# A change to a kernel

A Trainium2 kernel in raw Bass. Each change is traced through the code before it is run; then its result is given, and at the end why.

## The inputs

The reference program's inputs, by name, type and shape:

~~~text
x: float32 [4, 256, 128]
ctx_512: float32 [4, 256, 64]
L0_attn_in_w_cls: float32 [384, 128]
L0_attn_in_b_cls: float32 [384]
L0_attn_out_w_cls: float32 [128, 128]
L0_attn_out_b_cls: float32 [128]
L0_attn_in_w_loc: float32 [384, 128]
L0_attn_in_b_loc: float32 [384]
L0_attn_out_w_loc: float32 [128, 128]
L0_attn_out_b_loc: float32 [128]
L0_xattn_Wk: float32 [128, 128]
L0_xattn_bk: float32 [128]
L0_xattn_Wq: float32 [128, 128]
L0_xattn_bq: float32 [128]
L0_xattn_Wv: float32 [128, 128]
L0_xattn_bv: float32 [128]
L0_xattn_Wck: float32 [64, 128]
L0_xattn_bck: float32 [128]
L0_xattn_Wcq: float32 [128, 128]
L0_xattn_bcq: float32 [128]
L0_xattn_Wcv: float32 [64, 128]
L0_xattn_bcv: float32 [128]
L0_xattn_Wp: float32 [128, 128]
L0_xattn_bp: float32 [128]
L0_ffn_norm_weight: float32 [128]
L0_ffn_router_weight: float32 [16, 128]
L0_ffn_router_bias: float32 [16]
L0_ffn_fc1_weight: float32 [16, 512, 128]
L0_ffn_fc1_bias: float32 [16, 512]
L0_ffn_fc2_weight: float32 [16, 128, 512]
L0_ffn_fc2_bias: float32 [16, 128]
L1_attn_w_ln_z: float32 [128, 128]
L1_attn_b_ln_z: float32 [128]
L1_attn_w_dt: float32 [128, 128]
L1_attn_b_dt: float32 [128]
L1_attn_w_y: float32 [128, 128]
L1_attn_b_y: float32 [128]
L1_attn_w_yact: float32 [128, 128]
L1_attn_b_yact: float32 [128]
L1_attn_h0: float32 [128]
L1_attn_w_fc: float32 [512, 128]
L1_attn_b_fc: float32 [512]
L1_attn_w_fcact: float32 [512, 128]
L1_attn_b_fcact: float32 [512]
L1_attn_w_out: float32 [128, 512]
L1_attn_b_out: float32 [128]
L1_attn_g_sio: float32 [128]
L1_attn_g_ffn: float32 [128]
L1_xattn_Wq: float32 [128, 128]
L1_xattn_bq: float32 [128]
L1_xattn_Wk: float32 [64, 128]
L1_xattn_bk: float32 [128]
L1_xattn_Wv: float32 [64, 128]
L1_xattn_bv: float32 [128]
L1_xattn_Wo: float32 [128, 128]
L1_xattn_bo: float32 [128]
L1_ffn_Wr: float32 [128, 8]
L1_ffn_W1: float32 [8, 128, 192]
L1_ffn_W2: float32 [8, 192, 128]
L1_ffn_W3: float32 [8, 128, 192]
~~~

## The kernel

This version passes the check below. Parts that the changes do not touch are left out, as marked.

~~~python
import concourse.bass as bass
from concourse import mybir
from collections import namedtuple
from contextlib import ExitStack
F32 = mybir.dt.float32
BF16 = mybir.dt.bfloat16
U32 = mybir.dt.uint32
ALU = mybir.AluOpType
ACT = mybir.ActivationFunctionType
AX = mybir.AxisListType
BATCH, SEQ, D = 4, 256, 128
CTX_D = 64
HEADS, HD = 16, 8
WIN = 16
P = 128
TILES = BATCH * SEQ // P
TOK = BATCH * SEQ
QT = SEQ // P
E0, F0 = 16, 512
CAP = TOK // E0
PAIRS = E0 // 2
FT = F0 // P
# ... lines 23 to 27 left out
TAKEN = -3e38
# ... lines 29 to 42 left out
HALF = HEADS // 2
# ... lines 44 to 47 left out
LW = P + WIN
# ... lines 49 to 69 left out
def memory(nc, ctx):
# ... lines 71 to 76 left out
    m.dve_done, m.dve_count = ctx.enter_context(nc.semaphore("dve_done")), [0]
    def sb(name, shape, dt=F32):
        return ctx.enter_context(nc.sbuf_tensor(name, shape, dt))
    m.sb = sb
    m.bank = [ctx.enter_context(nc.psum_tensor(f"bank{i}", [P, 512], F32)) for i in range(8)]
# ... lines 82 to 89 left out
    m.xT = [sb(f"xT{i}", [P, TOK]) for i in range(2)]
    m.ctxT = sb("ctxT", [CTX_D, TOK])
    m.xres = sb("xres", [P, TILES, D])
# ... lines 93 to 104 left out
    m.ident = sb("ident", [P, P])
    m.identb = sb("identb", [P, P], BF16)
# ... lines 107 to 111 left out
    m.qk32 = [sb(f"qk32_{i}", [P, 2 * SEQ]) for i in range(2)]
# ... lines 113 to 119 left out
    m.hid = sb("hid", [P, 2, 512])
# ... lines 121 to 135 left out
def row(m, name):
    return m.rows[:, ROWS.index(name), :]
# ... lines 138 to 149 left out
def chain(engine, sem, count=None):
    count = [0] if count is None else count
    def link(ins):
        count[0] += 1
        ins.then_inc(sem, 1)
        engine.wait_ge(sem, count[0])
    return link
class ClassToken:
    def __init__(self, nc, m, dram, ctx):
        self.nc, self.m, self.dram = nc, m, dram
        def sem(n):
            m.stage_sems.append(nc.alloc_semaphore("pre_" + n))
            return m.stage_sems[-1]
        sb = lambda n, s, d=F32: ctx.enter_context(nc.sbuf_tensor("pre_" + n, s, d))
        self.in_w, self.in_x, self.in_c, self.in_rows, self.in_res = sem("in_w"), sem("in_x"), sem("in_c"), sem("in_rows"), sem("in_res")
        self.act_count = [0]
        self.const, self.achain, self.halves, self.rest = sem("const"), sem("achain"), sem("halves"), sem("rest")
# ... lines 167 to 169 left out
        self.uses = [(slot, "cls", i) for i, slot in enumerate(S_CLS[2:])]
# ... lines 171 to 182 left out
    def sync(self, sp, slot):
        m, dram = self.m, self.dram
# ... lines 185 to 197 left out
        if slot in S_LOADS:
# ... lines 199 to 210 left out
    def gpsimd(self, pool, slot):
# ... lines 212 to 223 left out
        def select(t, keep, fill, base, cm, pattern):
            step(g.affine_select(out=t, in_=t, compare_op=keep, fill=fill, base=base,
                                 pattern=pattern, channel_multiplier=cm))
# ... lines 227 to 259 left out
    def tensor(self, pe, slot):
        m, t, B = self.m, self.nc.tensor, self.m.bank
# ... lines 262 to 265 left out
        if slot == S_CLS[0]:
            t.matmul(B[3][:, 0:BATCH], w128(m, "cls_q"), m.xT[0][:, 0:TOK:SEQ], start=True, stop=True).then_inc(self.s_q, 1)
# ... lines 268 to 273 left out
        if slot == S_CLS[1]:
            pe.wait_ge(self.const, self.constants)
            pe.wait_ge(self.s_ke, 2)
            pe.wait_ge(self.s_qe, 1)
            for b in range(BATCH):
                t.matmul(B[3 + b // 2][0:HEADS, (b % 2) * SEQ:(b % 2 + 1) * SEQ], self.qblk[:, b, :],
                         self.kc[:, b * SEQ:(b + 1) * SEQ], start=True, stop=True).then_inc(self.s_sc, 1)
            pe.wait_ge(self.s_ve, 2)
        if slot == S_CLS[2]:
            pe.wait_ge(self.halves, len(H128) + len(H64))
            pe.wait_ge(self.m1_read, self.m1_no["cls", 0])
# ... lines 285 to 288 left out
            ins.then_inc(self.m1_full, 1)
        if slot == S_CLS[3]:
            pe.wait_ge(self.m1_read, self.m1_no["cls", 1])
# ... lines 292 to 295 left out
            ins.then_inc(self.m1_full, 1)
        if slot == S_CLS[4]:
            pe.wait_ge(self.m1_read, self.m1_no["cls", 2])
# ... lines 299 to 301 left out
            ins.then_inc(self.m1_full, 1)
    def scalar(self, act, slot):
        m, s, B = self.m, self.nc.scalar, self.m.bank
        link = chain(act, self.achain, self.act_count)
# ... lines 306 to 308 left out
        if slot == S_CLS[0] + 1:
            act.wait_ge(self.s_q, 1)
            link(s.activation(self.q4[:, :], B[3][:, 0:BATCH], ACT.Identity, bias=scol(m, "cls_q"), scale=SCALE))
            for c in range(2):
                act.wait_ge(self.s_k, c + 1)
                s.activation(self.kc[:, 512 * c:512 * c + 512], B[c][:, :], ACT.Identity,
                             bias=col(m, "cls_k")).then_inc(self.s_ke, 1)
        if slot == S_CLS[1] + 5:
            act.wait_ge(self.s_nm, 1)
            for b in range(BATCH):
                link(s.activation(self.pc[:, b, :], B[3 + b // 2][0:HEADS, (b % 2) * SEQ:(b % 2 + 1) * SEQ], ACT.Exp,
                                  bias=self.negm[:, b:b + 1], accum_out=self.den[:, b:b + 1]))
            s.copy(self.rd[:, :], self.den[:, :]).then_inc(self.s_ex, 1)
    def vector(self, dve, slot):
        m, v, B = self.m, self.nc.vector, self.m.bank
        link = chain(dve, m.dve_done, m.dve_count)
# ... lines 325 to 330 left out
        if slot == S_CLS[0] + 1:
            for name in H128[2:]:
                v.tensor_copy(half_dim_head(h128(m, name)), dim_half_head(w128(m, name))).then_inc(self.halves, 1)
            dve.wait_ge(self.const, 8)
            dve.wait_ge(self.achain, 2)
            v.tensor_tensor(self.qblk[:, :, :], self.hmask[:, :].unsqueeze(1).broadcast_to([P, BATCH, HEADS]),
                            self.q4[:, :].unsqueeze(2).broadcast_to([P, BATCH, HEADS]), ALU.mult).then_inc(self.s_qe, 1)
            dve.wait_ge(self.in_rows, 16)
            for c in range(2):
                dve.wait_ge(self.s_v, 4 * c + 4)
                v.tensor_tensor(self.vc[:, 4 * c:4 * c + 4, :], B[2 + 3 * c][:, :].rearrange("p (t e) -> p t e", e=D),
                                row(m, "cls_v").unsqueeze(1).broadcast_to([P, 4, D]), ALU.add).then_inc(self.s_ve, 1)
# ... lines 343 to 351 left out
        if slot == S_CLS[1] + 6:
            dve.wait_ge(self.s_ex, 1)
            link(v.reciprocal(self.negm[:, :], self.rd[:, :]))
            v.tensor_tensor(self.pc[:, :, :], self.pc[:, :, :], self.negm[:, :].unsqueeze(2).broadcast_to([HEADS, BATCH, SEQ]),
                            ALU.mult).then_inc(self.s_pn, 1)
        if slot == S_CLS[2] + 1:
            dve.wait_ge(self.m1_full, self.m1_no["cls", 0] + 1)
            v.tensor_copy(self.pcT[:, :, :], B[7][:, 0:TILES * HEADS].rearrange("p (t h) -> p t h", h=HEADS)).then_inc(self.m1_read, 1)
        if slot == S_CLS[3] + 1:
            dve.wait_ge(self.m1_full, self.m1_no["cls", 1] + 1)
            v.tensor_tensor(self.cx[:, :, :], B[7][:, 0:BATCH * HEADS].rearrange("p (b h) -> p b h", h=HEADS),
                            self.hmask[:, :].unsqueeze(1).broadcast_to([P, BATCH, HEADS]), ALU.mult).then_inc(self.m1_read, 1)
            dve.wait_ge(self.m1_read, self.m1_no["cls", 1] + 1)
            v.tensor_reduce(self.cc[:, :], self.cx[:, :, :], AX.X, ALU.add).then_inc(self.s_cxe, 1)
        if slot == S_CLS[4] + 1:
            dve.wait_ge(self.m1_full, self.m1_no["cls", 2] + 1)
            v.tensor_tensor(m.cls_z[:, :, :], B[7][0:1, :].rearrange("p (b d) -> p b d", d=D),
                            m.x[0][0:1, 0:TILES:QT, :], ALU.add).then_inc(self.m1_read, 1)
            dve.wait_ge(self.m1_read, self.m1_no["cls", 2] + 1)
            link(v.tensor_tensor(m.cls_z[:, :, :], m.cls_z[:, :, :],
                                 row(m, "cls_o")[0:1].unsqueeze(1).broadcast_to([1, BATCH, D]), ALU.add))
# ... lines 373 to 386 left out
S_PARTS = (3, 3, 4, 5, 6, 7)
F_FIRST = 12
S_CLS = (1, 5, 38, 42, 46)
FC_PARTS = 16
S_PICK = 50
S_LOGITS = tuple(16 * n + (FAR, LAST)[n == BATCH - 1].x1t + 2 for n in range(BATCH))
S_WEIGHTS = 16 + FAR.x1t + 5
S_COMB = 98
U_TURN = 10
S_UNITS = range(105, 122, 2)
# ... lines 397 to 404 stand in the diff
    view = parts[:, :, :, :]
    (row, _), (term, _), (half, _), _ = view.ap
    return bass.AP(view.tensor, view.offset + term * a, [[row, P], [term * (b - a) + half, 2], [1, SEQ]])
def stack_rows(m, n, h, side, rows):
    base = P // 2 * (h // HALF)
    return m.stack[n % 4][base:base + rows, h % HALF, side, :]
def keep_warm(nc, m, bank, times):
    for _ in range(times):
        nc.tensor.matmul(bank[:, :], m.identb[:, :], m.causal_qk[:, 0:4, :], start=True, stop=True)
# ... lines 414 to 417 left out
def scaled_variance(nc, out, var, eps):
    return nc.gpsimd.tensor_scalar(out, var, 1.0 + eps, LN_EPS * eps, ALU.mult, ALU.add)
# ... lines 420 to 427 left out
def attention_pipeline(nc, m, jobs, tag, max_banks, side=None, then=None, cleared=False, fill=16, dve_first=False, tight=False):
# ... lines 429 to 438 left out
    B = m.bank
    NMX, NST = max_banks, 5 - max_banks
    MX, ST, PV, M0, M1 = B[0:NMX], B[NMX:5], B[5:6], B[6], B[7]
# ... lines 442 to 456 left out
    for uses in (m0, m1):
        assert len({slot for slot, _, _ in uses}) == len(uses), "two uses of a shared bank in one slot"
    m0_no = {(s, n): i for i, (_, s, n) in enumerate(m0)}
    m1_no = {(s, n): i for i, (_, s, n) in enumerate(m1)}
    with ctx:
        def sem(n):
            m.stage_sems.append(nc.alloc_semaphore(tag + n))
            return m.stage_sems[-1]
        m0_full, m0_read, m1_full, m1_read = sem("m0_full"), sem("m0_read"), sem("m1_full"), sem("m1_read")
# ... lines 466 to 468 left out
        max_mm, max_read, scores, exps, pv_done = sem("max_mm"), sem("max_read"), sem("scores"), sem("exps"), sem("pv_done")
        nm_split, nm_rem, nmT_in = sem("nm_split"), sem("nm_rem"), sem("nmT_in")
        ot_in, y_ready, yT_in, x1_ready, x1T_in = sem("ot_in"), sem("y_ready"), sem("yT_in"), sem("x1_ready"), sem("x1T_in")
        res_ready, var_ready, rstd_ready, veps_ready = sem("res_ready"), sem("var_ready"), sem("rstd_ready"), sem("veps_ready")
        ones_in, kept, kept_dve = sem("ones_in"), sem("kept"), sem("kept_dve")
        window, xs_ready = sem("window"), sem("xs_ready")
        for part in sides:
# ... lines 476 to 491 left out
        def at(slot, offset):
            return start.index(slot - offset) if slot - offset in start else None
        def late(slot, step, more=0):
# ... lines 495 to 519 left out
        def _(sp):
# ... lines 521 to 535 left out
        def _(pool):
            g = nc.gpsimd
            two = [P, 2, SEQ]
            def splitting(n, step):
# ... lines 540 to 544 left out
                src, parts = m.qk32[n % 2][:, :].rearrange("p (c t) -> p c t", c=2), m.qkl[n % 2]
# ... lines 546 to 570 left out
            def keep_window(n, h):
                pool.wait_ge(exps, 16 * n + h + 1)
                part = m.prob[h % 8][:, 0:QT * LW].rearrange("p (k c) -> p k c", k=QT)
                first = part[:, 0, 0:WIN + 1]
                g.affine_select(out=first, in_=first, compare_op=ALU.is_ge, fill=0.0, base=-1,
                                pattern=[[0, WIN + 1]], channel_multiplier=1).then_inc(window, 1)
                pool.wait_ge(window, 2 * windows[0] + 1)
                g.affine_select(out=part, in_=part, compare_op=ALU.is_ge, fill=0.0, base=WIN,
                                pattern=[[-WIN, QT], [1, LW]], channel_multiplier=-1).then_inc(window, 1)
                pool.wait_ge(window, 2 * windows[0] + 2)
                g.affine_select(out=part, in_=part, compare_op=ALU.is_ge, fill=0.0, base=WIN,
                                pattern=[[WIN, QT], [-1, LW]], channel_multiplier=1).then_inc(kept, 1)
                windows[0] += 1
            def keep_past(n, h):
                pool.wait_ge(exps, 16 * n + h + 1)
                part = m.prob[h % 8].rearrange("p (k c) -> p k c", k=2)[:, :, 0:P]
                g.affine_select(out=part, in_=part, compare_op=ALU.is_ge, fill=0.0, base=0,
                                pattern=[[0, 2], [1, P]], channel_multiplier=-1).then_inc(kept, 1)
# ... lines 589 to 615 left out
        def _(pe):
            t = nc.tensor
            for slot in range(slots):
# ... lines 619 to 650 left out
                if n is not None:
# ... lines 652 to 655 left out
                    for k in range(QT):
                        lo = j.b * SEQ + k * P
# ... lines 658 to 737 left out
                for k in range(QT):
                    n, r = inside(slot, S_PV + k)
                    if n is not None and r % 4 == 0:
# ... lines 741 to 757 left out
                        for a, b in zip(cuts, cuts[1:]):
                            for i in range(4):
                                h = 4 * g + i
                                lo = (g // 2) * SEQ
                                ins = t.matmul(PV[n % len(PV)][32 * i:32 * i + 32, lo + a:lo + b],
                                               m.vaug[n % 4][:, k, h, :], m.prob[h % 8][:, o0 + a - q0:o0 + b - q0],
                                               start=(k == 0 and g % 2 == 0), stop=(k == 1 and g % 2 == 1),
                                               skip_group_check=True)
# ... lines 766 to 770 left out
        def _(act):
            s = nc.scalar
            for slot in range(slots):
# ... lines 774 to 776 left out
                if n is not None:
# ... lines 778 to 782 left out
                    s.activation(m.qk32[n % 2][:, SEQ:2 * SEQ], M0[:, SEQ:2 * SEQ], ACT.Identity,
                                 bias=j.cols[1]).then_inc(m0_read, 1)
# ... lines 785 to 831 left out
        def _(dve):
            v = nc.vector
            link = chain(dve, m.dve_done, m.dve_count)
            def split_first():
                src, parts = m.qk32[0][:, :].rearrange("p (c t) -> p c t", c=2), m.qkl[0]
# ... lines 837 to 851 left out
            for slot in range(slots):
# ... lines 853 to 857 left out
                if n is not None:
                    j = jobs[n]
                    dve.wait_ge(m1_full, m1_no["v", n] + 1)
                    if n >= 4:
                        dve.wait_ge(pv_done, 4 * (n - 3))
# ... lines 863 to 868 left out
                    ins.then_inc(m1_read, 1)
                    dve.wait_ge(m1_read, m1_no["v", n] + 1)
                    v.sem_inc(v_in, 1)
# ... lines 872 to 877 left out
                if n is not None:
# ... lines 879 to 893 left out
                    v.sem_inc(y_ready, 1)
                n = late(slot, OUT, 1)
                if n is not None and jobs[n].out:
                    j = jobs[n]
                    o, i = j.out, out_no[n]
                    dve.wait_ge(m1_full, m1_no["a_out", n] + 1)
                    dve.wait_ge(res_ready, i + 1)
                    ts = slice(QT * j.b, QT * j.b + QT)
                    v.tensor_tensor(m.z[:, :, :], M1[:, 0:SEQ].rearrange("p (q d) -> p q d", q=QT),
                                    m.xres[:, ts, :], ALU.add).then_inc(m1_read, 1)
                    dve.wait_ge(m1_read, m1_no["a_out", n] + 1)
# ... lines 905 to 912 left out
                if n is not None and jobs[n].out:
# ... lines 914 to 916 left out
                    if n in scaled:
# ... lines 918 to 920 left out
                        ins.then_inc(xs_ready, 1)
# ... lines 922 to 924 left out
                    ins.then_inc(x1_ready, 1)
                n = at(slot, S_SHIFT - 2)
                if n is not None:
# ... lines 928 to 933 left out
                    v.tensor_tensor(parts[:, :, HEADS:2 * HEADS], x[:, :, :], parts[:, :, 0:HEADS],
                                    ALU.subtract).then_inc(nm_split, 1)
                n, r = inside(slot, S_MAX)
                if n is not None and r < len(jobs[n].units):
# ... lines 938 to 942 left out
                    v.tensor_reduce(m.nmax[n % 2][:, qt, h0:h0 + nh],
                                    MX[c % NMX][:, 0:nh * (k1 - k0)].rearrange("p (h k) -> p h k", h=nh),
                                    AX.X, ALU.max, negate=True).then_inc(max_read, 1)
            if then:
                then.vector_on(dve)
def layer0_attention(nc, m, dram):
    with ExitStack() as ctx:
# ... lines 950 to 952 left out
        for b in range(BATCH):
            j = Job(LOCAL, b, "local", m.xT[0], m.xT[0], P, (h128(m, "loc_q"), h128(m, "loc_k"), w128(m, "loc_v")),
                    (scol(m, "loc_q"), col(m, "loc_k")), row(m, "loc_v"),
                    out=dict(w=w128(m, "loc_o"), bias="loc_o", x=m.x[0], y=m.x[1], xT=m.xT[1], cls=True, wait=None))
            j.out_of = None
            jobs.append(j)
        for b in range(BATCH):
# ... lines 960 to 963 left out
            j = Job(FULL, b, "cross", m.xT[1], m.ctxT, CTX_D, (h128(m, "cross_q"), h64(m, "cross_k"), w64(m, "cross_v")),
                    (scol(m, "cross_q"), col(m, "cross_k")), row(m, "cross_v"), first=True,
                    out=dict(w=w128(m, "self_o"), bias="self_o", x=m.x[1], y=m.x[2], xT=None, cls=False, wait=b + 1))
            j.out_of = b + 1
            jobs.append(j)
        attention_pipeline(nc, m, jobs, "l0_", max_banks=3, side=lambda c: [ClassToken(nc, m, dram, c), choice], then=choice,
                           fill=F_FIRST, tight=True)
def layer1_cross(nc, m, router, last_norm, top2):
    jobs = []
    for b in range(BATCH):
        j = Job(FULL, b, "enc", m.xT[1], m.ctxT, CTX_D, (h128(m, "enc_q"), h64(m, "enc_k"), w64(m, "enc_v")),
                (scol(m, "enc_q"), col(m, "enc_k")), row(m, "enc_v"),
                out=dict(w=w128(m, "enc_o"), bias="enc_o", x=m.x[1], y=m.x[2], xT=m.xT[0], cls=False, wait=None))
# ... lines 977 to 979 left out
def expert_choice(nc, m, dram, ctx, rec):
    part = Core()
    sem = lambda n: m.ctx.enter_context(nc.semaphore("moe_" + n))
    sb = lambda n, s, d=F32: ctx.enter_context(nc.sbuf_tensor("moe_" + n, s, d))
    B = m.bank
    a = m.arena
    bf = lambda lo, n: a[:, lo:lo + n].bitcast(BF16)
    onehot = bf(0, 4096).rearrange("p (t s) -> p t s", t=TILES)
    onehotT = bf(4096, 4096).rearrange("p (r t) -> p r t", r=PAIRS)
    fc2 = a[:, 8192:16384].rearrange("p (e f d) -> p e f d", e=E0, f=FT)
    xn = a[:, 16384:17408].rearrange("p (t d) -> p t d", t=TILES)
# ... lines 991 to 1003 stand in the diff
    inv = sb("inv", [P, TILES])
    gate = sb("gate", [P, TILES, E0])
    pick = sb("pick", [P, TILES, E0])
    grem = sb("grem", [P, TILES, E0])
    gl = sb("gl", [P, TILES, 3, E0], BF16)
    gslot = sb("gslot", [P, PAIRS])
    iota_s = sb("iota_s", [P, CAP], BF16)
    iota_i = sb("iota_i", [P, CAP], mybir.dt.int32)
# ... lines 1012 to 1019 stand in the diff
    hid = [m.hid[:, i, :].rearrange("p (a b c) -> p a b c", a=2, c=CAP) for i in range(2)]
    hact = [m.qk32[i][:, :].rearrange("p (a b c) -> p a b c", a=2, c=CAP) for i in range(2)]
    yg = m.xT[1][:, :].rearrange("p (r d) -> p r d", d=D)
    ygl = bf(17408, 1536).rearrange("p (l r d) -> p l r d", l=3, r=PAIRS)
    r_in, w_in, fc2_in, const, pchain = sem("r_in"), sem("w_in"), sem("fc2_in"), sem("const"), sem("pchain")
    xn_ready, xnT_mm, xnT_in, lg_mm, lg_in = [sem(n) for n in ("xn_ready", "xnT_mm", "xnT_in", "lg_mm", "lg_in")]
    lgT_mm, lgT_in, pos_ready, posT_mm, posT_in, pos_out, slotted = [sem(n) for n in (
        "lgT_mm", "lgT_in", "pos_ready", "posT_mm", "posT_in", "pos_out", "slotted")]
    spread = [sem(f"spread{k}") for k in range(PAIRS // 2)]
    pos_rows = nc.dram_tensor("pos_rows", (E0, TOK), BF16).ap()
    xnl_ready, oh_ready, xe_mm, xe_in, gl_ready, gs_mm, gs_in = [sem(n) for n in (
# ... lines 1031 to 1044 stand in the diff
                sp.dma_start(b2[64 * half:64 * half + 64, :, :], src.to_broadcast([64, PAIRS, D])).then_inc(w_in, 16)
# ... lines 1046 to 1057 stand in the diff
        for k in range(PAIRS // 2):
            sp.wait_ge(spread[k], 64)
        sp.wait_ge(h_mm, PAIRS)
# ... lines 1061 to 1070 stand in the diff
        pool.wait_ge(const, 1)
        link(g.tensor_copy(pmod[:, :], pmod_i[:, :]))
        link(g.tensor_scalar(pm64[:, :], pmod[:, :], float(CAP + 1), -float(CAP), ALU.is_ge, ALU.mult))
# ... lines 1074 to 1091 stand in the diff
        for k in range(4):
            ts = slice(2 * k, 2 * k + 2)
            pool.wait_ge(var_ready, k + 1)
            link(scaled_variance(nc, m.veps[:, ts], m.mv[:, ts, 1], RMS_EPS))
# ... lines 1096 to 1140 stand in the diff
            for c in range(2):
                for l in range(3):
                    ins = t.matmul(B[c][:, :], xnl[:, l, i, :], onehot[:, i, 512 * c:512 * c + 512],
                                   start=(i == 0 and l == 0), stop=(i == TILES - 1 and l == 2))
                if i == TILES - 1:
                    ins.then_inc(xe_mm, 1)
        keep_warm(nc, m, B[7], F_EXPERT)
        pe.wait_ge(xe_in, 2)
        pe.wait_ge(m.fc_loaded, 16 * FC_PARTS)
        pe.wait_ge(fc2_in, 16)
        def second(r):
            pe.wait_ge(h_act, r + 1)
            for f in range(FT):
                for half in range(2):
                    ins = t.matmul(B[4 + r // 4][64 * half:64 * half + 64, (r % 4) * D:(r % 4 + 1) * D],
                                   hact[r % 2][:, half, f, :], fc2[:, 2 * r + half, f, :],
                                   start=(f == 0), stop=(f == FT - 1), skip_group_check=True)
# ... lines 1158 to 1165 left out
        def scatter(c):
            pe.wait_ge(ygl_ready, c + 1)
            for i in range(TILES):
                for r in range(4 * c, 4 * c + 4):
                    for l in range(3):
                        ins = t.matmul(out_rows(i), onehotT[:, r, i * P:(i + 1) * P],
                                       ygl[:, l, r, :], start=False, stop=(r == PAIRS - 1 and l == 2), skip_group_check=True)
                if c == 1:
                    ins.then_inc(out_mm, 1)
        for r in range(PAIRS):
            if r >= 2:
                pe.wait_ge(h_in, r - 1)
            for half in range(2):
                keep_warm(nc, m, B[7], F_EXPERT)
                e = 2 * r + half
                for f in range(FT):
                    o = (half * FT + f) * CAP
                    ins = t.matmul(B[r % 2][:, o:o + CAP], m.fcw[:, e * F0 + f * P:e * F0 + (f + 1) * P],
                                   xeT[:, e * CAP:(e + 1) * CAP], start=True, stop=True)
            ins.then_inc(h_mm, 1)
            if r >= 1:
                second(r - 1)
            if r == 3:
                slot_gates()
        second(PAIRS - 1)
        pe.wait_ge(gs_in, PAIRS)
        pe.wait_ge(slotted, PAIRS)
        for i in range(TILES):
            t.matmul(out_rows(i), m.ident[:, :], x2[:, i, :], start=(i % 2 == 0), stop=False, skip_group_check=True)
# ... lines 1195 to 1231 stand in the diff
            act.wait_ge(xe_mm, c + 1)
            s.copy(xeT[:, 512 * c:512 * c + 512], B[c][:, :]).then_inc(xe_in, 1)
        for r in range(PAIRS):
            act.wait_ge(h_in, r + 1)
            if r >= 2:
# ... lines 1237 to 1270 stand in the diff
                            iota_s[:, :].unsqueeze(1).broadcast_to([P, E0, CAP]),
                            posT[:, i, :].unsqueeze(2).broadcast_to([P, E0, CAP]), ALU.is_equal).then_inc(oh_ready, 1)
        def slots_of(r):
            if r % 2 == 0:
                dve.wait_ge(spread[r // 2], 64)
            v.tensor_scalar(onehotT[:, r, :], onehotT[:, r, :], pmod[:, :], None, ALU.is_equal).then_inc(slotted, 1)
        def bias_in(r):
            dve.wait_ge(h_mm, r + 1)
            if r >= 2:
                dve.wait_ge(h_act, r - 1)
            v.tensor_tensor(hid[r % 2][:, :, :, :].rearrange("p o f c -> p (o f) c"),
                            B[r % 2][:, :].rearrange("p (g c) -> p g c", c=CAP),
                            b1[:, 2 * r:2 * r + 2, :].rearrange("p o f -> p (o f)").unsqueeze(2).broadcast_to([P, 2 * FT, CAP]),
                            ALU.add).then_inc(h_in, 1)
        def softmax():
            dve.wait_ge(ex_in, 1)
            link(v.tensor_reduce(red[:, :], gate[:, :, :], AX.X, ALU.add))
            link(v.reciprocal(inv[:, :], red[:, :]))
            link(v.tensor_tensor(gate[:, :, :], gate[:, :, :], inv[:, :].unsqueeze(2).broadcast_to([P, TILES, E0]), ALU.mult))
            link(v.tensor_scalar(pick[:, :, :], posT[:, :, :], 1.0, None, ALU.is_ge))
            link(v.tensor_tensor(gate[:, :, :], gate[:, :, :], pick[:, :, :], ALU.mult))
        def assigned():
            link(v.tensor_reduce(red[:, :], gate[:, :, :], AX.X, ALU.add))
            link(v.tensor_scalar(inv[:, :], red[:, :], 0.0, None, ALU.is_equal))
# ... lines 1295 to 1297 left out
        def gate_terms():
# ... lines 1299 to 1301 left out
            v.tensor_tensor(gl[:, :, 2, :], grem[:, :, :], gl[:, :, 1, :], ALU.subtract).then_inc(gl_ready, 1)
# ... lines 1303 to 1315 left out
        def y_terms(c):
# ... lines 1317 to 1321 left out
            v.tensor_tensor(ygl[:, 2, rs], rem, ygl[:, 1, rs], ALU.subtract).then_inc(ygl_ready, 1)
# ... lines 1323 to 1351 left out
        def norm_out(k):
# ... lines 1353 to 1356 left out
            if k % 2:
                ins.then_inc(rec.xn_ready, 1)
# ... lines 1359 to 1367 left out
    part.sync, part.gpsimd, part.tensor, part.scalar, part.vector = sync, gpsimd, tensor, scalar, vector
    part.sync_on, part.gpsimd_on, part.tensor_on, part.scalar_on, part.vector_on = sync_on, gpsimd_on, tensor_on, scalar_on, vector_on
    return part
def recurrence(nc, m, dram, ctx):
    part = Core()
    sem = lambda n: m.ctx.enter_context(nc.semaphore("rec_" + n))
    sb = lambda n, s, d=F32: ctx.enter_context(nc.sbuf_tensor("rec_" + n, s, d))
    B = m.bank
    a = m.arena
    x3, xr = m.x[0], m.x[2]
    xnT, xn = m.xT[0], m.x[1]
    zg, fg, og, sg, h, yT = [a[:, 8192 + 1024 * i:9216 + 1024 * i] for i in range(6)]
    hid = [a[:, 14336:16384].rearrange("p (f t) -> p f t", f=FT), a[:, 8192:10240].rearrange("p (f t) -> p f t", f=FT)]
# ... lines 1381 to 1384 left out
    ms_ready, rs_ready, xn_ready, tr_mm, tr_in = [sem(n) for n in ("ms_ready", "rs_ready", "xn_ready", "tr_mm", "tr_in")]
# ... lines 1386 to 1391 left out
    part.xn_ready = xn_ready
    def tiles(c):
# ... lines 1394 to 1396 left out
    def sync_on(sp):
        sp.dma_start(m.fcw[:, 0:4608], dram["last"]).then_inc(m.last_loaded, 16)
    def gpsimd_on(pool):
        g = nc.gpsimd
        def power(c, done, count):
            g.tensor_tensor(m.rstd[:, tiles(c)], m.veps[:, tiles(c)], m.eps[:, 0:1].broadcast_to([P, 4]), ALU.pow).then_inc(done, 1)
            pool.wait_ge(done, count)
        def rows_back():
# ... lines 1405 to 1409 left out
            for c in range(2):
                pool.wait_ge(xn_ready, c + 1)
                g.tensor_tensor(x3[:, tiles(c), :], xn[:, tiles(c), :], m.rstd[:, tiles(c)].unsqueeze(2).broadcast_to([P, 4, D]),
                                ALU.mult).then_inc(scaled_in, 1)
# ... lines 1414 to 1486 left out
    def scalar_on(act):
        s = nc.scalar
        def turned(c, g, count):
            act.wait_ge(tr_mm, count)
            s.activation(xnT[:, cols(c)], B[c][:, :], ACT.Copy, scale=col(m, g)).then_inc(tr_in, 1)
# ... lines 1492 to 1521 left out
    def vector_on(dve):
        v = nc.vector
        link = chain(dve, m.dve_done, m.dve_count)
        def by_tile(t):
            return t.rearrange("p (t d) -> p t d", d=D)
# ... lines 1527 to 1592 left out
    part.sync_on, part.gpsimd_on, part.tensor_on, part.scalar_on, part.vector_on = sync_on, gpsimd_on, tensor_on, scalar_on, vector_on
    return part
class LastNorm:
    def __init__(self, nc, m):
        self.nc, self.m = nc, m
        sem = lambda n: m.ctx.enter_context(nc.semaphore("late_" + n))
        self.uses = [(S_NORMED, "normed", 0)]
# ... lines 1600 to 1628 left out
        link = chain(dve, m.dve_done, m.dve_count)
# ... lines 1630 to 1643 left out
class Router:
    def __init__(self, nc, m, out, ctx):
        self.nc, self.m, self.out = nc, m, out
        sem = lambda n: m.ctx.enter_context(nc.semaphore("top_" + n))
        sb = lambda n, s, d=F32: ctx.enter_context(nc.sbuf_tensor("top_" + n, s, d))
        self.uses = [(slot, "lg", n) for n, slot in enumerate(S_LOGITS)] + [(S_COMB, "comb", 0)]
# ... lines 1650 to 1652 left out
        self.wr = sb("wr", [P, E1])
        self.lg = sb("lg", [P, TILES, E1])
        self.top = sb("top", [P, TILES, 8])
# ... lines 1656 to 1666 left out
    def logits(self, bank, n):
# ... lines 1668 to 1705 left out
    def turned(self, bank, c):
        return self.nc.scalar.copy(self.combT[:, 512 * c:512 * c + 512], bank[0:E1, :])
# ... lines 1708 to 1730 left out
    def tensor(self, pe, slot):
        M1 = self.m.bank[7]
        if slot in S_LOGITS:
# ... lines 1734 to 1751 left out
        link = chain(dve, m.dve_done, m.dve_count)
        for n, first in enumerate(S_LOGITS):
# ... lines 1754 to 1768 left out
class Top2:
    def __init__(self, nc, m, out, router):
        self.nc, self.m, self.out, self.router = nc, m, out, router
        sem = lambda n: m.ctx.enter_context(nc.semaphore("top_" + n))
        B, a = m.bank, m.arena
        self.uses = []
        self.w1, self.w3 = m.fcw[:, 0:HT * P], m.fcw[:, HT * P:2 * HT * P]
        self.w2 = m.fcw[:, 2 * HT * P:3 * HT * P].rearrange("p (f d) -> p f d", d=D)
        self.hid = [a[:, 16384 + 512 * i:16896 + 512 * i] for i in range(2)]
# ... lines 1778 to 1782 left out
        self.var_ready, self.rstd_ready, self.stored, self.done = sem("var_ready"), sem("rstd_ready"), sem("stored"), sem("done")
    def hidden(self, pe, u):
        m, t, B = self.m, self.nc.tensor, self.m.bank
# ... lines 1786 to 1794 left out
        xT = m.xT[0][:, 512 * c:512 * c + 512]
# ... lines 1796 to 1831 left out
        if slot in S_UNITS:
# ... lines 1833 to 1880 left out
        link = chain(dve, m.dve_done, m.dve_count)
# ... lines 1882 to 1908 left out
def build(nc, dram, out):
    with ExitStack() as ctx:
        m = memory(nc, ctx)
        layer0_attention(nc, m, dram)
        last = {"wr": dram["last_r"], "y": out}
        router = Router(nc, m, last, ctx)
        layer1_cross(nc, m, router, LastNorm(nc, m), Top2(nc, m, last, router))
def kernel(**inputs):
# ... lines 1917 to 1970 left out
    dram = {k: nc.dram_tensor("in_" + k, v.shape, mybir.dt.from_np(v.dtype), kind="ExternalInput").ap() for k, v in arrays.items()}
# ... lines 1972 to 1975 left out
~~~

## The check

Each version is built for the chip and then run in the instruction-level simulator with its race detector on. The run must end, and the outputs must be finite and agree with the reference within bounds. A version can fail by a data race, a semaphore race, a deadlock, NaN or inf, wrong values, a read of memory that it has not written, or a refusal by the build. The simulator fills memory that was never written with NaN and refuses most reads of bytes that still belong to an earlier tile.

## Change 1, to the kernel above

~~~diff
--- before.py
+++ after.py
@@ -397,8 +397,11 @@
 S_NORMED, S_NEEDED = 10, 32 - PRE
 S_LOADS = list(range(96, 96 + 2 * (FC_PARTS + 3), 2))
 F_ROUTE = 18
-GROUPS = ((0, 512), (512, 768), (768, 1024))
-S_ROUTER, S_NORM_COL, S_OPEN = 140, 226, 230
+QUARTER = P // BATCH
+EARLY = QUARTER * (BATCH - 1)
+S_ROUTER, S_NORM_COL, S_OPEN = 140, 186, 226
+S_TURN, S_ROUTED = ((196, 0, 4), (216, 4, 6)), ((199, (0, 1)), (219, (2,)))
+S_DRAW, S_GATHER, S_MERGE = 222, 230, (238, 238, 239, 242, 242)
 def stack_rest(nc, m, sem, side):
     nc.gpsimd.memset(m.stack_sides[:, :, side, :], (0.0, BF16_ONES)[side]).then_inc(sem, 1)
 def q_then_k(parts, a, b):
@@ -991,13 +994,22 @@
     xnl = bf(17408, 1536).rearrange("p (l t d) -> p l t d", l=3, t=TILES)
     xeT = a[:, 18944:19968]
     xnT = m.xT[0]
-    logits = m.xres[0:E0, :, :].rearrange("p t d -> p (t d)")
-    work = m.x[0][0:E0, :, :].rearrange("p t d -> p (t d)")
-    top8 = sb("top8", [E0, 8])
-    ones = sb("ones", [E0, TOK], BF16)
-    posb = sb("posb", [E0, TOK], BF16)
-    taken = m.xT[0][0:E0, 0:TOK // 2].bitcast(BF16)
-    count = m.xT[0][0:E0, TOK // 2:TOK].bitcast(BF16)
+    flat = m.hid[:, :, :].rearrange("p a c -> p (a c)")
+    logits = flat[:, 0:SEQ]
+    pooled = flat[0:E0, SEQ:2 * SEQ + CAP]
+    three = flat[0:E0, 2 * SEQ + CAP:3 * SEQ]
+    lists = flat[0:EARLY, 3 * SEQ + CAP:3 * SEQ + 2 * CAP]
+    highest = flat[0:E0, 3 * SEQ + 2 * CAP:3 * SEQ + 3 * CAP]
+    work = m.qk32[0][0:EARLY, 0:SEQ]
+    ones = sb("ones", [P, SEQ], BF16)
+    posb = sb("posb", [P, SEQ], BF16)
+    compared = m.xT[0][:, 0:SEQ].bitcast(BF16).rearrange("p (k t) -> p k t", k=2)
+    ranks = m.xT[0][:, SEQ:2 * SEQ].bitcast(BF16).rearrange("p (k t) -> p k t", k=2)
+    placed = m.xT[0][:, 2 * SEQ:3 * SEQ].bitcast(BF16).rearrange("p (k t) -> p k t", k=2)
+    kept = m.xT[0][:, 3 * SEQ:3 * SEQ + SEQ // 2].bitcast(BF16)
+    fact = sb("fact", [P, 3])
+    before_it = sb("before_it", [P, P], BF16)
+    of_expert = sb("of_expert", [P, P], BF16)
     posT = sb("posT", [P, TILES, E0], BF16)
     lgT = sb("lgT", [P, TILES, E0])
     red = sb("red", [P, TILES])
@@ -1012,8 +1024,8 @@
     pmod_i = sb("pmod_i", [P, 1], mybir.dt.int32)
     pmod = sb("pmod", [P, 1])
     pm64 = sb("pm64", [P, 1])
-    wr = sb("wr", [P, E0])
-    rb = sb("rb", [E0, 1])
+    wr = sb("wr", [P, QUARTER])
+    rb = sb("rb", [P, 1])
     norm_col = sb("norm_col", [P, 1])
     b1 = sb("b1", [P, E0, FT])
     b2 = sb("b2", [P, PAIRS, D])
@@ -1031,14 +1043,18 @@
         "xnl_ready", "oh_ready", "xe_mm", "xe_in", "gl_ready", "gs_mm", "gs_in")]
     h_mm, h_in, h_act, y_mm, ygl_ready, out_mm = [sem(n) for n in (
         "h_mm", "h_in", "h_act", "y_mm", "ygl_ready", "out_mm")]
+    padded, counted, count_mm, drawn = sem("padded"), sem("counted"), sem("count_mm"), sem("drawn")
     var_ready, rms_ready, ex_in, rounds, turning = sem("var_ready"), sem("rms_ready"), sem("ex_in"), sem("rounds"), sem("turning")
     x2, x3 = m.x[2], m.x[0]
     out_rows = lambda i: (B[2], B[3], B[6], B[7])[i // 2][:, (i % 2) * D:(i % 2 + 1) * D]
-    part.uses = [(S_NORM_COL, "norm_col", 0), (S_OPEN, "xs", 0)]
+    part.uses = ([(S_NORM_COL, "norm_col", 0)] + [(slot, "xs", k) for k, (slot, _, _) in enumerate(S_TURN)]
+                 + [(slot, "routed", k) for k, (slot, _) in enumerate(S_ROUTED)])
     def sync(sp, slot):
         if slot == S_ROUTER:
-            sp.dma_start(wr[:, :], dram["routerT"]).then_inc(r_in, 16)
-            sp.dma_start(rb[:, :], dram["router_b"]).then_inc(r_in, 16)
+            sp.wait_ge(padded, 2)
+            sp.dma_start(wr[:, 0:E0], dram["routerT"]).then_inc(r_in, 16)
+            for b in range(BATCH):
+                sp.dma_start(rb[QUARTER * b:QUARTER * b + E0, :], dram["router_b"]).then_inc(r_in, 16)
             sp.dma_start(b1[:, :, :], dram["fc1b"]).then_inc(w_in, 16)
             for half in range(2):
                 src = dram["fc2b"].rearrange("(r o) d -> o r d", o=2)[half:half + 1, :, :]
@@ -1046,12 +1062,13 @@
     def sync_on(sp):
         sp.wait_ge(part.pv_done, 12 * BATCH)
         sp.dma_start(fc2, dram["fc2T"]).then_inc(fc2_in, 16)
-        sp.wait_ge(r_in, 32)
+        sp.wait_ge(r_in, 16 + 16 * BATCH)
         sp.wait_ge(w_in, 48)
         sp.wait_ge(fc2_in, 16)
         sp.wait_ge(pos_ready, 1)
-        sp.dma_start(pos_rows, posb[:, :]).then_inc(pos_out, 16)
-        sp.wait_ge(pos_out, 16)
+        for b in range(BATCH):
+            sp.dma_start(pos_rows[:, b * SEQ:(b + 1) * SEQ], posb[QUARTER * b:QUARTER * b + E0, :]).then_inc(pos_out, 16)
+        sp.wait_ge(pos_out, 16 * BATCH)
         for e in range(E0):
             sp.dma_start(onehotT[CAP * (e % 2):CAP * (e % 2 + 1), e // 2, :],
                          pos_rows[e:e + 1, :].to_broadcast([CAP, TOK])).then_inc(spread[e // 4], 16)
@@ -1061,10 +1078,13 @@
         rec.sync_on(sp)
     pool_count = [0]
     def gpsimd(pool, slot):
+        g = nc.gpsimd
+        link = chain(pool, pchain, pool_count)
+        if slot == S_ROUTER - 2:
+            g.memset(wr[:, :], 0.0).then_inc(padded, 1)
+            g.memset(rb[:, :], 0.0).then_inc(padded, 1)
         if slot != S_OPEN:
             return
-        g = nc.gpsimd
-        link = chain(pool, pchain, pool_count)
         link(g.iota(iota_i[:, :], pattern=[[1, CAP]], base=1, channel_multiplier=0))
         link(g.iota(pmod_i[:, :], pattern=[[0, 1]], base=1, channel_multiplier=1))
         g.tensor_copy(iota_s[:, :], iota_i[:, :]).then_inc(const, 1)
@@ -1074,18 +1094,28 @@
         g.tensor_tensor(pmod[:, :], pmod[:, :], pm64[:, :], ALU.add).then_inc(const, 1)
         pool.wait_ge(const, 2)
         g.memset(ones[:, :], 1.0).then_inc(const, 1)
-        pool.wait_ge(const, 3)
+        g.memset(fact[:, :], 0.0).then_inc(const, 1)
+        for matrix, quarters in ((before_it, range(1, BATCH)), (of_expert, range(1 - BATCH, BATCH))):
+            link(g.memset(matrix[:, :], 0.0))
+            for q in quarters:
+                link(g.affine_select(out=matrix[:, :], in_=matrix[:, :], compare_op=ALU.not_equal, fill=1.0,
+                                     base=QUARTER * q, pattern=[[-1, P]], channel_multiplier=1))
+        g.sem_inc(const, 1)
+        pool.wait_ge(const, 5)
     def gpsimd_on(pool):
         g = nc.gpsimd
         link = chain(pool, pchain, pool_count)
-        pool.wait_ge(xnT_mm, 2)
-        pool.wait_ge(xn_ready, 2)
+        pool.wait_ge(part.xs_ready, BATCH)
+        pool.wait_ge(part.pv_done, 9 * BATCH)
+        link(g.tensor_tensor(xn, m.x[1][:, :, :], row(m, "moe_norm").unsqueeze(1).broadcast_to([P, TILES, D]), ALU.mult))
+        pool.wait_ge(xnT_mm, 1)
         link(g.tensor_copy(xnl[:, 0], xn))
         link(g.tensor_tensor(m.x[1][:, :, :], xn, xnl[:, 0], ALU.subtract))
         link(g.tensor_copy(xnl[:, 1], m.x[1][:, :, :]))
         g.tensor_tensor(xnl[:, 2], m.x[1][:, :, :], xnl[:, 1], ALU.subtract).then_inc(xnl_ready, 1)
         pool.wait_ge(xnl_ready, 1)
-        pool.wait_ge(lg_in, 3)
+        pool.wait_ge(lg_in, 1)
+        pool.wait_ge(part.x1_ready, 2 * BATCH)
         pool.wait_ge(fc2_in, 16)
         nc.clear_and_free_semaphores(m.stage_sems)
         m.stage_sems = []
@@ -1096,45 +1126,48 @@
             g.tensor_tensor(m.rms[:, ts], m.veps[:, ts], m.eps[:, 0:1].broadcast_to([P, 2]), ALU.pow).then_inc(rms_ready, 1)
             pool.wait_ge(rms_ready, k + 1)
         rec.gpsimd_on(pool)
-    def turned(pe, bank, first, tiles, done):
-        for i in tiles:
+    def turned(bank, first, last, done):
+        for i in range(first, last):
             ins = nc.tensor.transpose(bank[:, (i - first) * P:(i - first + 1) * P], m.x[1][:, i, :], m.ident[:, :])
         ins.then_inc(done, 1)
-    def routed(pe, bank, k):
-        pe.wait_ge(xnT_in, k + 1)
-        lo, hi = GROUPS[k]
-        nc.tensor.matmul(bank[0:E0, 0:hi - lo], wr[:, :], xnT[:, lo:hi], start=True, stop=True).then_inc(lg_mm, 1)
+    def routed(bank, sequences, done):
+        for b in sequences:
+            ins = nc.tensor.matmul(bank[QUARTER * b:QUARTER * (b + 1), 0:SEQ], wr[:, :], xnT[:, b * SEQ:(b + 1) * SEQ], start=True, stop=True)
+        ins.then_inc(done, 1)
     def tensor(pe, slot):
         t, M1 = nc.tensor, B[7]
         if slot == S_NORM_COL:
             pe.wait_ge(part.m1_read, part.m1_no["norm_col", 0])
             t.transpose(M1[:, 0:P], row(m, "moe_norm"), m.ident[:, :]).then_inc(part.m1_full, 1)
-        if slot == S_OPEN:
-            pe.wait_ge(part.m1_read, part.m1_no["xs", 0])
-            pe.wait_ge(part.xs_ready, 2)
-            turned(pe, M1, 0, range(0, 4), part.m1_full)
-        if slot == S_OPEN + 4:
-            pe.wait_ge(part.xs_ready, 3)
-            turned(pe, B[1], 4, range(4, 6), xnT_mm)
-        if slot == S_OPEN + 7:
-            pe.wait_ge(r_in, 32)
-            routed(pe, B[0], 0)
-        if slot == S_OPEN + 9:
-            routed(pe, B[2], 1)
+        for k, (at, lo, hi) in enumerate(S_TURN):
+            if slot == at:
+                pe.wait_ge(part.m1_read, part.m1_no["xs", k])
+                pe.wait_ge(part.xs_ready, hi // QT)
+                turned(M1, lo, hi, part.m1_full)
+        for k, (at, sequences) in enumerate(S_ROUTED):
+            if slot == at:
+                pe.wait_ge(r_in, 16 + 16 * BATCH)
+                pe.wait_ge(part.m1_read, part.m1_no["routed", k])
+                routed(M1, sequences, part.m1_full)
     def tensor_on(pe):
         t = nc.tensor
-        pe.wait_ge(part.xs_ready, 4)
-        turned(pe, B[3], 6, range(6, 8), xnT_mm)
-        routed(pe, B[1], 2)
-        pe.wait_ge(lg_in, 3)
-        for i in range(TILES):
-            t.transpose(B[4][:, i * E0:(i + 1) * E0], logits[:, i * P:(i + 1) * P], m.ident[0:E0, 0:E0]).then_inc(lgT_mm, 1)
-        pe.wait_ge(rounds, CAP // 8 - 1)
+        pe.wait_ge(part.xs_ready, BATCH)
+        turned(B[3], TILES - QT, TILES, xnT_mm)
+        pe.wait_ge(xnT_in, 1)
+        routed(B[1], (BATCH - 1,), lg_mm)
+        pe.wait_ge(lg_in, 1)
+        for q in range(QT):
+            t.transpose(B[4][:, q * P:(q + 1) * P], logits[:, q * P:(q + 1) * P], m.ident[:, :]).then_inc(lgT_mm, 1)
+        pe.wait_ge(drawn, 1)
         keep_warm(nc, m, B[7], F_ROUTE)
+        pe.wait_ge(counted, 1)
+        pe.wait_ge(const, 5)
+        t.matmul(B[2][:, 0:2], before_it[:, :], ranks[:, :, SEQ - 1], start=True, stop=False, skip_group_check=True)
+        t.matmul(B[2][:, 1:2], of_expert[:, :], ranks[:, 0, SEQ - 1:SEQ], start=False, stop=True, skip_group_check=True).then_inc(count_mm, 1)
         pe.wait_ge(pos_ready, 1)
-        for i in range(TILES):
-            t.transpose(B[5][:, i * E0 // 2:(i + 1) * E0 // 2].bitcast(BF16), posb[:, i * P:(i + 1) * P],
-                        m.identb[0:E0, 0:E0]).then_inc(posT_mm, 1)
+        for q in range(QT):
+            t.transpose(B[5][:, q * P // 2:(q + 1) * P // 2].bitcast(BF16), posb[:, q * P:(q + 1) * P],
+                        m.identb[:, :]).then_inc(posT_mm, 1)
         pe.wait_ge(xnl_ready, 1)
         for i in range(TILES):
             pe.wait_ge(oh_ready, i + 1)
@@ -1195,37 +1228,32 @@
         scatter(0)
         scatter(1)
         rec.tensor_on(pe)
-    def weighed_by_norm(act, bank, k):
-        lo, hi = GROUPS[k]
-        return nc.scalar.activation(xnT[:, lo:hi], bank[:, 0:hi - lo], ACT.Copy, scale=norm_col[:, :])
-    def with_bias(act, bank, k):
-        act.wait_ge(lg_mm, k + 1)
-        lo, hi = GROUPS[k]
-        nc.scalar.activation(logits[:, lo:hi], bank[0:E0, 0:hi - lo], ACT.Identity, bias=rb[:, :]).then_inc(lg_in, 1)
+    def weighed_by_norm(bank, lo, hi):
+        return nc.scalar.activation(xnT[:, lo * P:hi * P], bank[:, 0:(hi - lo) * P], ACT.Copy, scale=norm_col[:, :])
+    def with_bias(bank, sequences):
+        lanes = slice(QUARTER * sequences[0], QUARTER * (sequences[-1] + 1))
+        return nc.scalar.activation(logits[lanes, :], bank[lanes, 0:SEQ], ACT.Identity, bias=rb[lanes, :])
     def scalar(act, slot):
         s, M1 = nc.scalar, B[7]
         if slot == S_NORM_COL + 1:
             act.wait_ge(part.m1_full, part.m1_no["norm_col", 0] + 1)
             s.copy(norm_col[:, :], M1[:, 0:1]).then_inc(part.m1_read, 1)
             act.wait_ge(part.m1_read, part.m1_no["norm_col", 0] + 1)
-        if slot == S_OPEN + 1:
-            act.wait_ge(part.m1_full, part.m1_no["xs", 0] + 1)
-            weighed_by_norm(act, M1, 0).then_inc(part.m1_read, 1)
-            act.wait_ge(part.m1_read, part.m1_no["xs", 0] + 1)
-            s.sem_inc(xnT_in, 1)
-        if slot == S_OPEN + 5:
-            act.wait_ge(xnT_mm, 1)
-            weighed_by_norm(act, B[1], 1).then_inc(xnT_in, 1)
-        if slot == S_OPEN + 8:
-            act.wait_ge(r_in, 32)
-            with_bias(act, B[0], 0)
-        if slot == S_OPEN + 11:
-            with_bias(act, B[2], 1)
+        for k, (at, lo, hi) in enumerate(S_TURN):
+            if slot == at + 1:
+                act.wait_ge(part.m1_full, part.m1_no["xs", k] + 1)
+                weighed_by_norm(M1, lo, hi).then_inc(part.m1_read, 1)
+        for k, (at, sequences) in enumerate(S_ROUTED):
+            if slot == at + 1:
+                act.wait_ge(r_in, 16 + 16 * BATCH)
+                act.wait_ge(part.m1_full, part.m1_no["routed", k] + 1)
+                with_bias(M1, sequences).then_inc(part.m1_read, 1)
     def scalar_on(act):
         s = nc.scalar
-        act.wait_ge(xnT_mm, 2)
-        weighed_by_norm(act, B[3], 2).then_inc(xnT_in, 1)
-        with_bias(act, B[1], 2)
+        act.wait_ge(xnT_mm, 1)
+        weighed_by_norm(B[3], TILES - QT, TILES).then_inc(xnT_in, 1)
+        act.wait_ge(lg_mm, 1)
+        with_bias(B[1], (BATCH - 1,)).then_inc(lg_in, 1)
         act.wait_ge(lgT_in, 1)
         s.activation(gate[:, :, :], lgT[:, :, :], ACT.Exp).then_inc(ex_in, 1)
         for c in range(2):
@@ -1237,34 +1265,61 @@
                 act.wait_ge(y_mm, r - 1)
             s.activation(hact[r % 2][:, :, :, :], hid[r % 2][:, :, :, :], ACT.Gelu).then_inc(h_act, 1)
         rec.scalar_on(act)
-    def weighed_rows(lo, hi):
-        return nc.vector.tensor_tensor(xn[:, lo:hi], m.x[1][:, lo:hi, :], row(m, "moe_norm").unsqueeze(1).broadcast_to([P, hi - lo, D]), ALU.mult)
+    def draw(link, source, out, spent, i):
+        v = nc.vector
+        eight = out[:, 8 * i:8 * i + 8]
+        link(v.max(eight, spent if i else source))
+        if i < CAP // 8 - 1:
+            link(v.match_replace(out=spent, in_to_replace=eight, in_values=spent if i else source, imm_value=TAKEN))
     def vector(dve, slot):
-        if slot == S_OPEN + 2:
-            dve.wait_ge(part.xs_ready, 3)
-            dve.wait_ge(part.pv_done, 9 * BATCH)
-            weighed_rows(0, 6).then_inc(xn_ready, 1)
+        v = nc.vector
+        link = chain(dve, m.dve_done, m.dve_count)
+        if slot == S_DRAW:
+            dve.wait_ge(part.m1_read, part.m1_no["routed", 1] + 1)
+        if S_DRAW <= slot < S_DRAW + CAP // 8:
+            draw(link, logits[0:EARLY, :], lists, work, slot - S_DRAW)
+        if slot == S_GATHER:
+            for b in range(BATCH - 1):
+                link(v.tensor_copy(three[:, CAP * b:CAP * (b + 1)], lists[QUARTER * b:QUARTER * b + E0, :]))
+        for i, at in enumerate(S_MERGE):
+            if slot == at:
+                draw(link, three, pooled[:, 0:CAP], three, i)
     def vector_on(dve):
         v = nc.vector
         link = chain(dve, m.dve_done, m.dve_count)
-        dve.wait_ge(part.xs_ready, 4)
-        weighed_rows(6, 8).then_inc(xn_ready, 1)
-        dve.wait_ge(lg_in, 3)
+        for i in range(len(S_MERGE), CAP // 8):
+            draw(link, three, pooled[:, 0:CAP], three, i)
+        dve.wait_ge(lg_in, 1)
+        link(v.tensor_copy(pooled[:, CAP:CAP + SEQ], logits[EARLY:EARLY + E0, :]))
         for i in range(CAP // 8):
-            src = logits if i == 0 else work
-            v.max(top8[:, :], src[:, :]).then_inc(rounds, 1)
-            dve.wait_ge(rounds, i + 1)
-            link(v.match_replace(out=work[:, :], in_to_replace=top8[:, :], in_values=src[:, :], imm_value=TAKEN))
-        dve.wait_ge(const, 3)
-        link(v.tensor_scalar(taken, work[:, :], TAKEN, None, ALU.is_equal))
-        link(v.tensor_tensor_scan(count, ones[:, :], taken, 0.0, ALU.mult, ALU.add))
-        v.tensor_tensor(posb[:, :], count, taken, ALU.mult).then_inc(pos_ready, 1)
-        dve.wait_ge(lgT_mm, 8)
-        lt = B[4][:, 0:TILES * E0].rearrange("p (t e) -> p t e", e=E0)
-        link(v.tensor_reduce(red[:, :], lt, AX.X, ALU.max))
-        v.tensor_tensor(lgT[:, :, :], lt, red[:, :].unsqueeze(2).broadcast_to([P, TILES, E0]), ALU.subtract).then_inc(lgT_in, 1)
-        dve.wait_ge(posT_mm, 8)
-        v.tensor_copy(posT[:, :, :], B[5][:, 0:TILES * E0 // 2].bitcast(BF16).rearrange("p (t e) -> p t e", e=E0)).then_inc(posT_in, 1)
+            draw(link, pooled, highest, pooled, i)
+            if i == CAP // 16 - 1:
+                v.sem_inc(drawn, 1)
+        dve.wait_ge(const, 5)
+        for b in range(BATCH):
+            link(v.tensor_copy(fact[QUARTER * b:QUARTER * b + E0, 0:1], highest[:, CAP - 1:CAP]))
+        for k, op in enumerate((ALU.is_gt, ALU.is_equal)):
+            link(v.tensor_scalar(compared[:, k, :], logits, fact[:, 0:1], None, op))
+        for k in range(2):
+            link(v.tensor_tensor_scan(ranks[:, k, :], ones[:, :], compared[:, k, :], 0.0, ALU.mult, ALU.add))
+        v.sem_inc(counted, 1)
+        dve.wait_ge(count_mm, 1)
+        link(v.tensor_copy(fact[:, 1:3], B[2][:, 0:2]))
+        for k in range(2):
+            link(v.scalar_tensor_tensor(out=placed[:, k, :], in0=ranks[:, k, :], scalar=fact[:, 1 + k:2 + k], in1=compared[:, k, :],
+                                        op0=ALU.add, op1=ALU.mult))
+        link(v.tensor_scalar(kept, placed[:, 1, :], float(CAP), None, ALU.is_le))
+        link(v.tensor_tensor(kept, kept, placed[:, 1, :], ALU.mult))
+        v.tensor_tensor(posb[:, :], placed[:, 0, :], kept, ALU.add).then_inc(pos_ready, 1)
+        dve.wait_ge(lgT_mm, QT)
+        by_seq = lambda x: x.rearrange("p (q b e) -> p b q e", q=QT, b=BATCH)[:, :, :, 0:E0]
+        by_tile = lambda x: x.rearrange("p (b q) e -> p b q e", b=BATCH)
+        lt = by_seq(B[4][:, 0:QT * P])
+        top = red[:, :].rearrange("p (b q) -> p b q", b=BATCH)
+        link(v.tensor_reduce(top, lt, AX.X, ALU.max))
+        v.tensor_tensor(by_tile(lgT[:, :, :]), lt, top.unsqueeze(3).broadcast_to([P, BATCH, QT, E0]), ALU.subtract).then_inc(lgT_in, 1)
+        dve.wait_ge(posT_mm, QT)
+        v.tensor_copy(by_tile(posT[:, :, :]), by_seq(B[5][:, 0:QT * P // 2].bitcast(BF16))).then_inc(posT_in, 1)
         dve.wait_ge(posT_in, 1)
         for i in range(TILES):
             v.tensor_tensor(onehot[:, i, :].rearrange("p (e s) -> p e s", e=E0),
~~~

### Trace

1. Hunks in order.
- Constants: `GROUPS` goes; `QUARTER`=32, `EARLY`=96. `S_NORM_COL` becomes 186, `S_OPEN` 226, and `S_TURN`, `S_ROUTED`, `S_DRAW`, `S_GATHER`, `S_MERGE` are new.
- Buffers: logits, lists and pools become slices of `m.hid`; `work` is in `qk32[0]`; `compared`, `ranks`, `placed`, `kept` are in `xT[0]`; `fact`, `before_it`, `of_expert` are new. `wr` becomes [128,32] and `rb` [128,1].
- Semaphores `padded`, `counted`, `count_mm`, `drawn`; `part.uses` has five M1 uses.
- Sync: five router loads, four position stores.
- Pool: padding, matrices, `xn` moved here, new wait `part.x1_ready`.
- PE, ACT: turns and routing on bank 7 in the slots, sequence 3 on B[3]/B[1], transposes into B[4]/B[5], counting in B[2].
- DVE: sliced draws, merge, threshold, ranking, new layouts.

2. Slices of `flat` (1024 fp32 columns): logits 0:256, `pooled` 256:576, `three` 576:768, `lists` 832:896, `highest` 896:960. Nothing overlaps. `three` is 192 = 3*64 wide and `pooled` 320 = 64+256. `ones` and `posb` shrink from 2048 to 512 bytes each, `top8` goes, and the additions are about 590 bytes, so space falls.

3. Padding. Pool slot 138 issues two memsets, each incrementing `padded`. SP at slot 140 waits for 2 and then loads `wr[:, 0:E0]` and `rb` rows 32b..32b+15. `r_in` reaches 16+64=80, and every wait is for 80, the full sum, so no partial DMA count satisfies it. Columns 16..31 of `wr` and the spare `rb` rows are zero, hence spare logits lanes are finite zeros. Nothing unwritten is read there.

4. Does routing read `xnT` before ACT has written it, now that the `xnT_in` increment in the slots is gone? ACT's `weighed_by_norm(M1, lo, hi).then_inc(part.m1_read, 1)` fires on completion of the `xnT` write. PE at 199 has `pe.wait_ge(part.m1_read, part.m1_no["routed", k])`, which counts every earlier M1 use, the turn at 196 included. Turn 0 covers tiles 0..3, columns 0:512, and routing takes sequences 0 and 1. Turn 1 covers 512:768 and routing takes sequence 2. `xs_ready` waits are 4//2=2 and 6//2=3. The order is closed, provided M1 numbering follows slots, which lines left out define.

5. Routing output: `bank[32b:32b+32, 0:256]`, M=32, at partition 0, 32, 64 or 96. The Trainium skill's PSUM page says the zero region is the bank times the quadrants written, so two `start=True` matmuls in different quadrants do not clear each other. The increment sits on the second matmul, and that page's engine account says matmuls complete in program order. ACT then reads lanes 0:64, later 64:96 and 96:128, with `rb` on the same lanes.

6. Slot waits and deadlock. PE at 216 waits for three scaled sequences; DVE at 222 waits for `m1_read` past routed 1, met by ACT at 220. One danger is `xs_ready` 3 being produced by DVE at or after 222, another is M1 slot collisions, which the printed assertion would refuse. The job start table is left out. The old code waited for 3 at slot 232 and for 4 only after the slots, which neither confirms nor contradicts the new placing. Likewise `S_MERGE` ending at 242 needs at least 243 slots; the count is not printed.

7. Draws. Slots 222..229 take i=0..7 on 96 lanes: trip 0 reads logits and writes `work`; trip 3 reads `work` and rewrites it; trip 7 only takes the max. Slot 230 gathers three lists of 64 to partitions 0..15. Merge trips 0..4 run in slots and 5..7 in `vector_on`, in place in `three`. Each has `link`, so the same-engine read-after-write has its semaphore wait. `pooled[:, 64:320]` is copied after `lg_in` ≥ 1. Eight more draws leave the 64th highest of 1024 at `highest[:, 63]`; anything outside a list's top 64 cannot be needed above the threshold. Copies across partitions have one input and start on multiples of 32.

8. Is `work` or `xT[0]` still in use by others? `compared` overwrites `xnT` only after `lg_in`, which follows `lg_mm`, the last reader. `qk32[0]` is filled from M0 per job; its other readers at slot 222 are in left-out lines, though all jobs' projections should precede.

9. Ranking. `affine_select` fills 1 where p - m + 32q = 0, so `before_it` has m = p+32q for q=1..3: sums over earlier quarters. `of_expert` has q from -3 to 3: all quarters. First matmul gives B[2] column 0 = greater before, column 1 = equal before; the second, `start=False` on column 1, finds the bits set and adds the total greater. Greater tokens get 1..G, equal ones G+1 onward, and `is_le` 64 keeps exactly 64. Slot order differs from before, but it is used consistently by gathering and scattering. Counts of 256 and 768 are exact in bf16; larger rounded places exceed 64 anyway.

10. `fact` column 0 starts zero on spare lanes and 16 rows per quarter are filled after `const` ≥ 5. That total needs ones, fact and the final `sem_inc`, the last issued after linked matrix writes, so 5 means all are complete. `fact[:, 1:3]` is read from B[2] after `count_mm`; PE reuses B[2] later, past `pos_ready`.

11. Layouts. Transposing 128 lanes gives column q*128+32b+e; `"p (q b e) -> p b q e"` with 0:E0 maps to tile 2b+q, matching `by_tile`. B[5] holds 128 fp32 columns as 256 bf16 with even contiguous runs. Free dims number three, as the operand encoding allows. `pos_rows` receives four blocks, and the wait is for 64, the full sum.

12. Pool's `xn` follows `xs_ready` 4, and `m.x[1]` is overwritten only after `xnT_mm` 1, which follows all earlier transposes on PE. Does the semaphore clear race with DVE's waits? The old cover, `xn_ready`, is gone. The replacement `pool.wait_ge(part.x1_ready, 2 * BATCH)` counts eight `ins.then_inc(x1_ready, 1)`, for four local and four cross outputs; the last should come in a DVE slot after 222. SP's `pv_done` wait is covered by `fc2_in`, PE and ACT by `lg_in`. Where `x1_ready` is attached to the part is left out.

13. Forecast. No printed line yields a fault. Remaining risk lies in unseen slot tables: M1 collisions, slot count, and DVE's place at the clear. The riskiest access is the clear of stage semaphores, closed by the `x1_ready` wait; next is routing's read of `xnT`, closed by the `m1_read` wait. A pass is the likelier outcome.

Verdict before the run: it passes the check (chance of passing: 77 in 100).

### Result

The version passed the check. It also gave the right result on a Trainium2 chip.

## Why change 1 passed

A near version failed with a semaphore race:

~~~text
SemaphoreRace: Pool (I-832) clears semaphore 220:l0_x1_ready from 8 to 0 but is not ordered after these increments of it, which may then land after it:
  DVE (I-5657) (incremented it to 8)
~~~

From that version to this one:

~~~diff
--- before.py
+++ after.py
@@ -1116,4 +1116,5 @@
         pool.wait_ge(xnl_ready, 1)
         pool.wait_ge(lg_in, 1)
+        pool.wait_ge(part.x1_ready, 2 * BATCH)
         pool.wait_ge(fc2_in, 16)
         nc.clear_and_free_semaphores(m.stage_sems)
~~~

The easiest place to break is `nc.clear_and_free_semaphores(m.stage_sems)` in `gpsimd_on`. The deciding rule comes from the message: a clear must be ordered after every earlier increment of the semaphore it clears.

The old code waited there for `xn_ready` 2. DVE raised that in `vector_on`, behind all its slot work. The change moves the `xn` product to Pool and drops that wait.

The remaining waits do not reach the end of DVE's slot work. `lg_in` 1 comes from ACT, behind PE's routing, and PE and Pool both wait for `xs_ready` to reach `BATCH`. In the printed DVE code `ins.then_inc(xs_ready, 1)` stands before `ins.then_inc(x1_ready, 1)`, so four scaled sequences say nothing about the eighth `x1_ready`.

The near version shows this: Pool I-832 clears `l0_x1_ready` from 8 to 0, unordered after DVE I-5657, which raised it to 8. The only line that differs is `pool.wait_ge(part.x1_ready, 2 * BATCH)`. Four local and four cross jobs have `out`, so 2 * 4 = 8 is the full count and the wait covers the increment the message names. The near version on a chip: not run.

The trace in hindsight. The forecast was right. Step 12 decided it: it noted that `xn_ready` had gone from Pool, named the clear of the stage semaphores as the danger, and counted eight increments behind the new wait.



Step 6 rested on the unprinted job start table and slot count, step 8 on other readers of `qk32[0]`, step 4 on the M1 numbering, and step 12 on where `x1_ready` is attached to the part. The "should come in a DVE slot after 222" there was a guess. The pass settles for this build that the slots raise no deadlock or collision.

To carry over. When work moves from one engine to another and its wait goes with it, check whether that wait also ordered a semaphore clear, and find, for each cleared semaphore, a remaining wait that follows its last increment.
